# A change to a kernel

A Trainium2 kernel in raw Bass. Each change is traced through the code before it is run; then its result is given, and at the end why.

## The inputs

From the reference program:

~~~python
kernel_name = 'mk_adj_preln_d4_adj_r2_d4a346'
~~~

The reference program's inputs, by name, type and shape:

~~~text
x: float32 [4096, 128]
adj: float32 [4096, 4096]
L0_gnn_weight: float32 [128, 128]
L0_gnn_bias: float32 [128]
L1_gnn_weight: float32 [256, 128]
L2_gnn_W: float32 [128, 128]
L3_gnn_W1: float32 [128, 128]
L3_gnn_b1: float32 [128]
L3_gnn_W2: float32 [128, 128]
L3_gnn_b2: float32 [128]
~~~

## The kernel

This version passes the check below. Parts that the changes do not touch are left out, as marked.

~~~python
import numpy as np
import concourse.bass as bass
from concourse import mybir
from contextlib import ExitStack
F32, BF16, F8, I32, U32 = (mybir.dt.float32, mybir.dt.bfloat16, mybir.dt.float8e4, mybir.dt.int32,
                           mybir.dt.uint32)
F32R = mybir.dt.float32r
ALU = mybir.AluOpType
ACT = mybir.ActivationFunctionType
AX = mybir.AxisListType.X
ts, ds = bass.ts, bass.ds
P = 128
G = 4
# ... lines 14 to 16 left out
MIN_DENOMINATOR = 1e-10
DISTANCE_EPS = 1e-10
# ... lines 19 to 30 stand in the diff
def program(nc, x, adj, w0, b0, w1, w2, w31, b31, w32, b32, out):
    N, F = x.shape
    NT = N // P
    NG = NT // G
# ... lines 35 to 38 left out
    with ctx:
        def sb(name, shape, dt):
            return ctx.enter_context(nc.sbuf_tensor(name, shape, dt))
        def sem(name):
# ... lines 43 to 48 stand in the diff
            spare = shared.enter_context(nc.sbuf_tensor("partsA", [P, NT * FW], BF16))
        ring3 = sb("adj_ring", [P, RING - 1, G, G * P], F32R)
        sb("ring_end", [P, (NT * FW * 2 - (RING - 1) * G * G * P * 4) // 4], F32)
        partsA = spare[:, :].rearrange("p (t w) -> p t w", t=NT)
        partsB = sb("partsB", [P, NT, FW], BF16)
# ... lines 54 to 66 stand in the diff
        gsc = sb("gsc", [P, G, FE], F32)
        rem = sb("rem", [P, G, FE], F32)
# ... lines 69 to 72 left out
        tmp = sb("tmp", [P, G, F], F32)
# ... lines 74 to 79 left out
        ident = sb("ident", [P, P], F32)
        identb = sb("identb", [P, P], BF16)
        tri = sb("tri", [P, P], BF16)
        diag_code = sb("diag_code", [P, P], BF16)
        code_row = sb("code_row", [P, P], F32)
# ... lines 85 to 89 left out
        blank = sb("blank_rows", [P, LIST], F32)
        blank_now = sb("blank_rows_now", [P, G, LIST], F32)
        cand = sb("cand", [P, NT, 8], F32)
        relu_junk = cand[:, :, :].rearrange("p b k -> p (b k)").bitcast(BF16).rearrange("p (q f) -> p q f", q=G)
        rest = sb("rest", [P, NT * 7], F32)
        rest2 = sb("rest2", [P, NT * 7], F32)
# ... lines 96 to 113 stand in the diff
        general_mask, general_cap = hT[:, 0:64], hT[:, 64:128]
        general_new, general_acc = hn[:, 0, :], hn[:, 1, :]
        ss = sb("ss", [P, 2, G], F32)
# ... lines 117 to 122 stand in the diff
        sqp = sb("sqp", [P, G, 3], BF16)
        SQT = first[:, :, :, :].bitcast(BF16).rearrange("p a b i -> p (a b i)")
# ... lines 125 to 127 left out
        TI, S = (spare[:, at + k * 2 * NT * TOP:at + (k + 1) * 2 * NT * TOP].bitcast(dt)
                     .rearrange("p (t k) -> p t k", k=TOP) for k, dt in ((0, I32), (1, F32)))
# ... lines 130 to 138 left out
        bank = [ctx.enter_context(nc.psum_tensor(f"bank{i}", [P, 512], F32)) for i in range(8)]
# ... lines 140 to 145 stand in the diff
        s_w0 = sem("first_weights_loaded")
        s_cleared = sem("floor_and_slots_cleared")
        s_blank = sem("blank_rows_stored")
# ... lines 149 to 159 left out
        s_gsc = sem("operand_ready")
# ... lines 161 to 169 left out
        s_code_used = sem("codes_used")
        s_list = sem("list_chain")
        s_prod = sem("product_in_psum")
        s_agg = sem("product_taken")
        s_lprod = sem("layer_product_in_psum")
        s_sum = sem("layer_product_taken")
        s_post = sem("post_chain")
        s_feat = sem("features_stored")
        s_deg = sem("degree_chain")
        s_found1 = sem("firsts_counted")
        s_found = sem("lists_counted")
        s_upto = sem("slot_sums_ready")
        s_counted = sem("list_counts_ready")
        s_list_idx = sem("list_indices_chain")
        s_listT = sem("list_counts_transposed")
        s_long = sem("longest_chain")
        s_missing = sem("control_in_psum")
        s_flag = sem("flag_ready")
# ... lines 188 to 195 left out
        s_fp_used = sem("first_features_taken")
        s_idx = sem("indices_staged")
# ... lines 198 to 204 stand in the diff
        s_slot = sem("ring_slot_used")
# ... lines 206 to 241 left out
        waited = {k: sem(f"{k}_has_waited") for k in ("pe", "act", "dve", "pool")}
        block = ctx.enter_context(nc.Block())
        class Count:
            def __init__(self, base):
                self.base, self.k = base, 0
            def up(self):
                self.k += 1
# ... lines 249 to 254 stand in the diff
                      + [(0, 6), (1, 6), (0, 7), (1, 7)])
# ... lines 256 to 266 left out
        def widen_waits(eng, g, c, who, fresh=False):
# ... lines 268 to 271 left out
            eng.sem_inc(waited[who], 1)
# ... lines 273 to 278 left out
        def grp(t, g):
            return t[:, ds(g * G, G)]
# ... lines 281 to 285 left out
        def _(sp):
# ... lines 287 to 318 left out
            for q in range(G):
                sp.wait_ge(s_stored[q], 16 * NG)
# ... lines 321 to 324 left out
            for q in range(G):
                sp.wait_ge(s_code, 8 * (NT - G + q + 1))
                load_panel(0, q)
            sp.wait_ge(s_feat, 16 * NG)
            sp.wait_ge(s_flag, 1)
            short = sp.value_load(control[0:1, 0:1], min_val=0, max_val=1 << 24)
            with sp.If(short > 0):
                with sp.Fori(0, NT) as t:
                    with sp.Fori(0, N // 64) as c:
                        m = t * (N // 64) + c
                        sp.wait_ge(s_gen_used, m + 1)
                        sp.dma_start(general_mask[:, :], adj[ts(t, P), ts(c, 64)]).then_inc(s_gen_m, 16)
# ... lines 337 to 346 stand in the diff
                             .rearrange("q p n -> p q n")).then_inc(s_piece[c], 16)
            for ps in range(1, 4):
                if ps == 3:
                    for c in range(NG):
                        sp.wait_ge(s_lprod, (2 * NG - 1) * G + c // 2 + 1)
                        load_piece(0, c)
                    for g, c in FIRST_PAIR:
                        wait_widened(sp, g, c)
                        load_piece(g + 1, c) if g == 0 else load_piece(2, c)
                    with sp.Fori(3, NG) as g:
                        for c in range(NG):
                            wait_widened(sp, g - 1, c)
                            load_piece(g, c)
                def turn(g, peeled):
                    for q in range(G):
                        if peeled and ps == 1:
                            sp.wait_ge(s_tri, 8 * (NT - G + q + 1))
                        elif peeled and ps == 3:
                            wait_widened(sp, NG - 1, 2 * q)
                            wait_widened(sp, NG - 1, 2 * q + 1)
# ... lines 367 to 372 stand in the diff
        def _(pe):
            pe.wait_ge(s_const, 8)
            pe.wait_ge(s_w0, 16)
            def aux_transposes(s, g):
# ... lines 377 to 379 left out
                for q in range(G):
                    i = pe.transpose(psT[:, q * P:(q + 1) * P], hn[:, q, :], ident[:, :])
                i.then_inc(s_hTp, 1)
            def aux_products(s, g):
                pe.wait_ge(s_hT, g + s * NG + 1)
                pe.wait_ge(s_gsc, g + SPLIT_OF_PREP[s] * NG + 1)
# ... lines 386 to 436 left out
            pe.wait_ge(s_code_used, 8 * NT + 4)
            def tri_chunk(g, q, c):
# ... lines 439 to 441 left out
                pe.sem_inc(waited["pe"], 1)
# ... lines 443 to 458 stand in the diff
                t = g * G + q
                for c in range(c0, c1):
                    pe.wait_ge(s_first, 8 * t + c + 3)
                    pe.wait_ge(s_fp_used, 8 * t + c + 1)
                    pe.sem_inc(waited["pe"], 1)
# ... lines 464 to 471 left out
                    elif q + 1 < G:
# ... lines 473 to 481 stand in the diff
                if not first_group:
# ... lines 483 to 489 left out
            def blocks(u, q, j0, j1):
                w = WIDTH[u]
                for j in range(j0, j1):
                    of_block = parts_of[u][:, j, :].rearrange("p (k f) -> p k f", k=3)[:, :, 0:w]
                    i = pe.matmul(bank[q][:, 0:3 * w], panel[:, q, j, :], of_block if w < FE else parts_of[u][:, j, :],
                                  start=(j == 0), stop=(j == NT - 1))
                return i
            def product(u, g, q, ps, j0=0, j1=NT):
                if j0 == 0:
                    pe.wait_ge(s_load[q], 16 * (g + ps * NG + 1))
# ... lines 500 to 623 left out
        def _(act):
# ... lines 625 to 685 left out
            act.wait_ge(s_deg, 3)
            act.activation(DSTD[:, :], DEG[:, :], ACT.Sqrt).then_inc(s_sstd, 1)
            def firsts(g, q, c0=0, c1=8):
                t = g * G + q
                for c in range(c0, c1):
                    act.wait_ge(s_tri, 8 * t + c + 1)
                    act.sem_inc(waited["act"], 1)
                    act.activation(first[:, q % 2, c * BPB:(c + 1) * BPB, :].rearrange("p b i -> p (b i)"),
                                   bank[2 + c % 2][:, :], ACT.Relu, saturate=False).then_inc(s_first, 1)
            def after(u, s, g, more=None):
                hT_of(s, g)
                if s in (1, 3):
                    side_of(s, g)
# ... lines 699 to 717 stand in the diff
                            std_of(1, g - 1)
# ... lines 719 to 721 left out
                    if q == 0 and not (peeled or second):
# ... lines 723 to 729 left out
            turn(1, False, True)
# ... lines 731 to 738 stand in the diff
                act.wait_ge(s_hw, g + 2 * NG + 1)
                for q in range(G):
                    i = act.activation(sq_junk[:, q, :], psW[:, q * P:(q + 1) * P], ACT.Square,
# ... lines 742 to 880 left out
            with act.Fori(0, NG // 2) as h:
                for r in range(2):
                    g = h * 2 + r
                    act.wait_ge(s_fin, g + 1)
                    act.dma_start(out[ds(g * G * P, G * P), :].rearrange("(t p) f -> p t f", p=P),
# ... lines 886 to 889 left out
        def _(pool):
            pool.iota(blank[:, :], pattern=[[0, LIST * P // BLANKS], [P, BLANKS // P]], base=0,
                      channel_multiplier=1, allow_small_or_imprecise_dtypes=True).then_inc(s_const, 1)
            pool.memset(ident[:, :], 0.0).then_inc(s_const, 1)
            pool.wait_ge(s_const, 2)
            pool.affine_select(out=ident[:, :], in_=ident[:, :], compare_op=ALU.not_equal, fill=1.0, base=0,
                               pattern=[[-1, P]], channel_multiplier=1).then_inc(s_const, 1)
            pool.iota(code_row[:, :], pattern=[[-1, P]], base=P, channel_multiplier=0,
# ... lines 898 to 904 stand in the diff
            pool.memset(ones3[:, :], 1.0)
            pool.memset(gsc[:, :, F:FE], 1.0).then_inc(s_const, 1)
            pool.wait_ge(s_const, 4)
            pool.tensor_copy(identb[:, :], ident[:, :]).then_inc(s_const, 1)
            pool.tensor_tensor(diag_code[:, :], ident[:, :], code_row[:, :], ALU.mult).then_inc(s_const, 1)
            pool.affine_select(out=tri[:, :], in_=ident[:, :], compare_op=ALU.is_ge, fill=-1.0, base=0,
                               pattern=[[-1, P]], channel_multiplier=1).then_inc(s_const, 1)
            pool.affine_select(out=ones3[:, :], in_=ones3[:, :], compare_op=ALU.is_ge, fill=0.0, base=2,
                               pattern=[[0, P]], channel_multiplier=-1).then_inc(s_const, 1)
            pool.sem_inc(s_rem, 1)
            pool.sem_inc(s_found1, 1)
            def remainder(u, g):
                pool.wait_ge(s_p0, g + u * NG + 1)
                pool.tensor_tensor(rem[:, :, :], gsc[:, :, :], part(u, g, 0), ALU.subtract).then_inc(s_rem, 1)
            def part2(u, g):
                m = g + THIRD[u] * NG
                pool.wait_ge(s_p1, m + 1)
                pool.tensor_tensor(part(u, g, 2), rem[:, :, :], part(u, g, 1), ALU.subtract).then_inc(s_parts, 1)
                pool.wait_ge(s_parts, m + 1)
# ... lines 924 to 932 stand in the diff
                remainder(0, g)
            part2(0, NG - 1)
# ... lines 935 to 945 stand in the diff
                pool.sem_inc(waited["pool"], 1)
                pool.tensor_scalar(found[:, q, 0:NT], cand[:, :, 0], 0.0, None, ALU.is_gt).then_inc(s_found1, 1)
                pool.wait_ge(s_list, 5 * (t + 1))
                pool.sem_inc(waited["pool"], 1)
                pool.tensor_scalar(found[:, q, NT:NT + LIST], listed[:, q, :], 0.0, None, ALU.is_gt).then_inc(s_found, 1)
            def turn(g, peeled):
                if not peeled:
                    pool.wait_ge(s_counted, 2 * g)
                for q in range(G):
# ... lines 955 to 957 left out
                    if q == 2 and not peeled:
# ... lines 959 to 981 stand in the diff
            def gathers(g, q):
                t = g * G + q
# ... lines 984 to 1003 stand in the diff
            with pool.Fori(0, NG) as g:
                split(3, g)
            def low(u, g):
                pool.wait_ge(s_p0, g + u * NG + 1)
                pool.tensor_tensor(halves[:, ds(g * G, G), 1, :], gsc[:, :, 0:F],
                                   halves[:, ds(g * G, G), 0, :].bitcast(F32), ALU.subtract).then_inc(s_rem, 1)
# ... lines 1010 to 1028 left out
            def last_gathers(g, q):
                t = NT + g * G + q
                pool.wait_ge(s_gath_used, t + 1)
                pool.tensor_copy(idx_now[:, q % 2, 0:TOP], TI[:, ds(g * G + q, 1), :].rearrange("p a k -> p (a k)")
                                 ).then_inc(s_idx, 1)
                pool.wait_ge(s_idx, t + 1)
                pool.sem_inc(waited["pool"], 1)
                for k in range(TOP):
                    pool.indirect_dma_start(gath[:, q % 2, k, :], None, g2_dram,
                                            bass.IndirectOffsetOnAxis(idx_now[:, q % 2, k:k + 1], axis=0)
# ... lines 1039 to 1043 left out
        def _(dve):
# ... lines 1045 to 1056 stand in the diff
                return B[k][:, :].unsqueeze(1).to_broadcast([P, G, F])
            def normalise(s, g):
# ... lines 1059 to 1064 left out
                dve.sem_inc(waited["dve"], 1)
# ... lines 1066 to 1077 left out
            def operand(s, g):
# ... lines 1079 to 1081 left out
                ps = psW[:, :].rearrange("p (q f) -> p q f", q=G)
# ... lines 1083 to 1086 left out
            def turn(g, peeled):
# ... lines 1088 to 1091 left out
                dve.tensor_copy(xg[:, :, :], grp(X, g)).then_inc(s_x, 1)
# ... lines 1093 to 1097 left out
            def take_product(u, T, q):
                dve.wait_ge(s_lprod, T + 1)
                w = WIDTH[u]
                dve.tensor_reduce(agg[:, q, 0:w], bank[q][:, 0:3 * w].rearrange("p (k f) -> p f k", k=3),
                                  axis=AX, op=ALU.add).then_inc(s_sum, 1)
            LSTEPS = 5
            def list_max(g, q, k, first_group=False):
                t = g * G + q
# ... lines 1106 to 1112 stand in the diff
                    dve.scalar_tensor_tensor(rest2[:, :], rest[:, :], listed[:, q, 7:8], rest[:, :],
                                             ALU.is_lt, ALU.mult).then_inc(s_list, 1)
                if k == 2:
                    dve.sem_inc(waited["dve"], 1)
                    dve.max(listed[:, q, 8:16], rest2[:, :]).then_inc(s_list, 1)
            def layer0_sum(g):
                dve.tensor_copy(grp(DEG, g), agg[:, :, F]).then_inc(s_deg_taken, 1)
                dve.tensor_tensor(tmp[:, :, :], agg[:, :, 0:F], bias3("b0"), ALU.add).then_inc(s_post, 1)
            def layer0_out(g, first_group):
                gsc_free(1, g)
                if not first_group:
                    dve.wait_ge(s_feat, 16 * g)
                dve.wait_ge(s_post, 2 * g + 1)
                dve.tensor_scalar(gsc[:, :, 0:F], tmp[:, :, :], 0.0, None, ALU.max).then_inc(s_post, 1)
            def count_found(g):
                dve.wait_ge(s_found, (g + 1) * G)
                dve.sem_inc(waited["dve"], 1)
# ... lines 1130 to 1132 left out
            def lists(g, q, peeled, second):
# ... lines 1134 to 1158 left out
                dve.tensor_reduce(agg[:, q, :], bank[q % 2][:, 0:FW].rearrange("p (k f) -> p f k", k=3),
                                  axis=AX, op=ALU.add).then_inc(s_agg, 1)
# ... lines 1161 to 1167 left out
                dve.tensor_tensor(r3, r3, cand[:, :, 1:8], ALU.add).then_inc(s_list, 1)
            def turn(g, peeled, second=False):
                for q in range(G):
                    lists(g, q, peeled, second)
# ... lines 1172 to 1177 left out
            dve.wait_ge(s_agg, NT + 2)
            layer0_sum(NG - 1)
            layer0_out(NG - 1, False)
            dve.wait_ge(s_post, 2 * NG)
# ... lines 1182 to 1213 stand in the diff
                CH = N // 64
                feats = rows[:, :, :].rearrange("p a (j f) -> p (a j) f", f=F)
                with dve.Fori(0, NT) as t:
                    dve.memset(general_acc[:, :], 0.0).then_inc(s_gen, 1)
                    with dve.Fori(0, CH) as c:
# ... lines 1219 to 1226 left out
                        dve.tensor_tensor(feats, feats, general_cap[:, :].unsqueeze(2).to_broadcast([P, 64, F]),
                                          ALU.min).then_inc(s_gen, 1)
                        dve.wait_ge(s_gen, k + 2)
                        dve.tensor_reduce(general_new[:, :], feats.rearrange("p j f -> p f j"), axis=AX,
# ... lines 1231 to 1235 left out
                        dve.sem_inc(s_gen_used, 1)
                    dve.tensor_copy(wide[:, ds(t, 1), :].rearrange("p a f -> p (a f)"), general_acc[:, :]
                                    ).then_inc(s_gen, 1)
# ... lines 1239 to 1267 stand in the diff
                c = Count(2 * NG + g * 3 + 1)
                dve.tensor_tensor(agg[:, :, 0:F], agg[:, :, 0:F], per_row(grp(NOROW, g)), ALU.add).then_inc(s_post, 1)
                dve.wait_ge(s_post, c.up())
                dve.tensor_tensor(xg[:, :, :], grp(X, g), agg[:, :, 0:F], ALU.add).then_inc(s_x, 1)
                dve.tensor_tensor(grp(X, g), grp(X, g), agg[:, :, 0:F], ALU.add).then_inc(s_post, 1)
                dve.wait_ge(s_post, c.up())
                normalise(1, g)
            def remainder(g):
                dve.wait_ge(s_p0, g + 2 * NG + 1)
                dve.tensor_tensor(rem[:, :, :], gsc[:, :, :], part(2, g, 0), ALU.subtract).then_inc(s_rem, 1)
            def part2(g):
                dve.wait_ge(s_p1, g + 2 * NG + 1)
                dve.tensor_tensor(part(2, g, 2), rem[:, :, :], part(2, g, 1), ALU.subtract).then_inc(s_parts, 1)
            def turn(g, peeled, second=False, last=False):
                firsts_max(g, 0, 0, peeled)
                if not (peeled or second):
                    remainder(g - 2)
                if not peeled:
                    pooled(0 if second else g - 1, G - 1, (g, 1))
                firsts_max(g, 0, 1)
# ... lines 1288 to 1293 stand in the diff
                firsts_max(g, 1, 1)
                if not peeled:
                    pool_post(g - 1)
# ... lines 1297 to 1302 stand in the diff
                    operand(1, g - 1)
                firsts_max(g, 3, 1)
            turn(0, True)
            turn(1, False, second=True)
# ... lines 1307 to 1609 left out
~~~

## The check

Each version is built for the chip and then run in the instruction-level simulator with its race detector on. The run must end, and the outputs must be finite and agree with the reference within bounds. A version can fail by a data race, a semaphore race, a deadlock, NaN or inf, wrong values, a read of memory that it has not written, or a refusal by the build. The simulator fills memory that was never written with NaN and refuses most reads of bytes that still belong to an earlier tile.

## Change 1, to the kernel above

~~~diff
--- before.py
+++ after.py
@@ -19,12 +19,15 @@
 SLOPE = 0.1
 TOP = 4
 LIST = 16
-BASE = 8
+MAIN = 6
+OVER = LIST - MAIN
+FIRSTS = 8
+BASE = 10
 BLANKS = 1024
 RING = 4
 ON_POOL = (1, 4, 7)
 ON_ACT = (0, 2, 3, 5, 6)
-MORE = (9, 10, 11, 12, 13, 14, 16)
+MORE = (11, 12, 13, 14, 16)
 FLT_MAX = float(np.finfo(np.float32).max)
 BALL_CLIP = float(np.float32(1.0) - np.float32(BALL_EPS))
 ARTANH_CLIP = float(0.5 * np.log((1.0 + BALL_CLIP) / (1.0 - BALL_CLIP)))
@@ -43,6 +46,7 @@
             return ctx.enter_context(nc.semaphore(name))
         adjT_dram = nc.dram_tensor("adjT_panels", (NT, P, NT * P // 2), BF16).ap()
         feat_dram = nc.dram_tensor("pool_features", (N + BLANKS, F), F32).ap()
+        over_dram = nc.dram_tensor("overflow_maxima", (N + BLANKS, F), F32).ap()
         g2_dram = nc.dram_tensor("last_features", (N, F), F32).ap()
         X = sb("X", [P, NT, F], F32)
         with ExitStack() as shared:
@@ -54,13 +58,19 @@
         side = sb("side", [P, NT, F], F32)
         with ExitStack() as shared:
             rows = shared.enter_context(nc.sbuf_tensor("rows", [P, 2, N], F32))
+        over_sel = rows[:, 0, 0:NT * P // 2].bitcast(BF16).rearrange("p (t s) -> p t s", t=NT)
+        over_rows = rows[:, 1, :].rearrange("p (t f) -> p t f", t=NT)
         halves = sb("layer_halves", [P, NT, 2, F], F32R)
+        rec = (side[:, :, :].rearrange("p t f -> p (t f)")[:, 0:NT * (OVER + 1)].bitcast(BF16)
+               .rearrange("p (t k w) -> p t k w", t=NT, k=2))
         panel = sb("panel", [P, G, NT, P], F8)
         first = sb("first", [P, 2, NT, P], F8)
         wide = sb("wide", [P, NT, F], F32)
         zT = wide[:, :, :].rearrange("p t f -> p (t f)")
         with ExitStack() as shared:
             gath = shared.enter_context(nc.sbuf_tensor("gath", [P, 2, LIST + 8, F], F32))
+        over_gath = gath[:, 0, MAIN + FIRSTS:MAIN + FIRSTS + OVER, :]
+        over_max = gath[:, 1, MAIN + FIRSTS, :]
         ring1 = sb("adj_ring_last", [P, G, G * P], F32R)
         wideT = sb("product_turned", [P, 2, G * P], F32)
         sb("gath_end", [P, 2 * (LIST + 8) * F - (G + 2) * G * P], F32)
@@ -96,18 +106,25 @@
         listed = sb("listed", [P, G, LIST], F32)
         found = sb("found", [P, G, NT + LIST], F32)
         IDX = sb("IDX", [P, NT, LIST], I32)
-        idx_now = sb("idx_now", [P, 2, LIST], I32)
+        idx_now = sb("idx_now", [P, 2, MAIN], I32)
+        is_over = sb("row_overflows", [P, NT], BF16)
+        over_before = sb("overflows_before", [P, NT], BF16)
+        ones_bf = sb("ones_bf", [P, P], BF16)
+        over_pos = rest2[:, 0:NT]
+        group_longest = rest2[:, NT:NT + NG]
+        over_blank = rest2[:, 64:64 + NG * (OVER + 1)].rearrange("p (g k) -> p g k", g=NG)
+        over_idx = rest[:, 0:NG * (OVER + 1)].bitcast(I32).rearrange("p (g k) -> p g k", g=NG)
+        over_now = rest[:, 128:128 + OVER + 1].bitcast(I32)
         DEG = sb("DEG", [P, NT], F32)
         FOUND = sb("FOUND", [P, NT], F32)
-        missing = sb("missing", [P, NT], F32)
+        missing = sb("missing", [P, 2, NT], F32)
         missing_n = sb("missing_n", [P, 1], F32)
         LISTN = sb("LISTN", [P, NT], F32)
         list_idx = sb("list_idx", [P, G, LIST], I32)
-        level = sb("level", [NT, 3, len(MORE)], F32)
-        longest = sb("longest", [NT, 2], F32)
-        upto = sb("upto", [NT, NT], F32)
-        parity = sb("parity", [NT, NT], I32)
-        control = sb("control", [1, 1 + 2 * NT], I32)
+        level = sb("level", [NG, 3, len(MORE)], F32)
+        longest = sb("longest", [NG, 2], F32)
+        upto = sb("upto", [NG, NG], F32)
+        control = sb("control", [1, 1 + 2 * NG], I32)
         NOROW = sb("NOROW", [P, NT], F32)
         DSTD = sb("DSTD", [P, NT], F32)
         DINV = sb("DINV", [P, NT], F32)
@@ -117,6 +134,7 @@
         nn = sb("nn", [P, 2, G], F32)
         v = [sb(f"v{i}", [P, G], F32) for i in range(16)]
         SQ = sb("SQ", [P, NT], F32)
+        row_code = SQ
         sqg = sb("sqg", [P, G], F32)
         sqh = sb("sqh", [P, G], F32)
         sqr = sb("sqr", [P, G], F32)
@@ -140,6 +158,7 @@
         psT, psW = bank[6], bank[7]
         pool_bank = [bank[0], bank[1], bank[4], bank[5]]
         psV = psT
+        over_ps = psW[:, 2 * P:2 * P + NG * (OVER + 1)]
         sq_junk = bank[4][:, :].rearrange("p (q f) -> p q f", q=G)
         s_loaded = sem("inputs_loaded")
         s_first_rows = sem("first_rows_loaded")
@@ -198,7 +217,18 @@
         s_gath = [sem(f"rows_gathered{i}") for i in range(2)]
         s_gath2 = [sem(f"nearest_gathered{i}") for i in range(2)]
         s_gath_used = sem("gathered_used")
-        s_max = sem("maxima_taken")
+        s_max_post = sem("overflow_joined")
+        s_over = sem("overflow_chain")
+        s_prefix = sem("overflow_prefix_in_psum")
+        s_sel = sem("overflow_selection_ready")
+        s_rec = sem("overflow_records_in_psum")
+        s_over_idx = sem("overflow_indices_chain")
+        s_over_now = sem("overflow_indices_staged")
+        s_over_gath = sem("overflow_rows_gathered")
+        s_over_max = sem("overflow_maxima_ready")
+        s_over_clear = sem("overflow_slots_cleared")
+        s_over_stored = sem("overflow_maxima_stored")
+        s_over_rows = sem("overflow_maxima_loaded")
         s_piece = [sem(f"piece_loaded{c}") for c in range(NG)]
         s_wide_act = sem("ring_slot_ready_act")
         s_wide_pool = sem("ring_slot_ready_pool")
@@ -249,6 +279,7 @@
                 return self.base + self.k
         parts_of = {0: partsA, 1: partsB, 2: partsA, 3: partsB, 4: partsA, 5: partsB}
         WIDTH = {0: FE, 2: F, 3: FE, 4: F, 5: F}
+        ISTEPS_OF_LIST = 11
         SPLIT_OF_PREP = {0: 0, 1: 2, 2: 3, 3: 4}
         THIRD = {0: 0, 1: 1, 2: 2, 3: 3, 5: 4}
         FIRST_PAIR = ([(0, c) for c in range(6)] + [(1, c) for c in range(6)]
@@ -337,10 +368,16 @@
                         sp.dma_start(rows[:, :, :].rearrange("p a n -> p (a n)"),
                                      feat_dram[ts(c, 64), :].rearrange("j f -> (j f)").partition_broadcast(P)
                                      ).then_inc(s_gen_f, 16)
+            def load_overflow(g):
+                sp.wait_ge(s_over_stored, 16 * (g + 1))
+                sp.dma_start(grp(over_rows, g),
+                             over_dram[ds(g * G * P, G * P), :].rearrange("(t p) f -> p t f", p=P)
+                             ).then_inc(s_over_rows, 16)
             with sp.Fori(1, NG) as g:
                 for q in range(G):
                     sp.wait_ge(s_tri, 8 * (g * G + q - G + 1))
                     load_panel(g, q)
+                load_overflow(g - 1)
             def load_piece(g, c):
                 sp.dma_start(piece[:, c, :, :].bitcast(BF16),
                              adjT_dram[ds(g * G, G), :, c * (G * P // 2):(c + 1) * (G * P // 2)]
@@ -367,6 +404,8 @@
                         else:
                             sp.wait_ge(s_lprod, (g + (ps - 1) * NG) * G + q - G + 1)
                         load_panel(g, q)
+                    if peeled and ps == 1:
+                        load_overflow(NG - 1)
                 turns(sp, turn)
             sp.wait_ge(s_g2, 16 * NG)
         @block.tensor
@@ -443,16 +482,19 @@
                 pe.matmul(bank[2 + c % 2][:, :], tri[:, :],
                           panel[:, q, c * BPB:(c + 1) * BPB, :].rearrange("p b i -> p (b i)"),
                           start=True, stop=True).then_inc(s_tri, 1)
-            pe.wait_ge(s_counted, 2 * NG)
-            pe.transpose(psW[0:NT, 0:P], LISTN[:, :], ident[:, :]).then_inc(s_listT, 1)
+            pe.wait_ge(s_counted, 2 * NG + 1)
+            pe.transpose(psW[0:NG, 0:P], group_longest[:, :], ident[:, :]).then_inc(s_listT, 1)
+            pe.wait_ge(s_list_idx, ISTEPS_OF_LIST * NG)
+            pe.matmul(bank[0][:, 0:NT], tri[:, :], is_over[:, :], start=True, stop=False)
+            pe.matmul(bank[0][:, 0:NT], ones_bf[:, :], over_before[:, :], start=False, stop=True).then_inc(s_prefix, 1)
             tri_chunk(0, 0, 0)
             tri_chunk(0, 0, 1)
             pe.wait_ge(s_deg, 3)
             pe.wait_ge(s_long, 5)
-            pe.wait_ge(s_upto, 3)
+            pe.wait_ge(s_upto, 2)
             pe.matmul(psT[0:1, 0:1], missing_n[:, 0:1], ones_col[:, 0:1], start=True, stop=True)
-            pe.matmul(psT[0:1, 1:1 + NT], longest[:, 0:1], ident[0:NT, 0:NT], start=True, stop=True)
-            pe.matmul(psT[0:1, 1 + NT:1 + 2 * NT], longest[:, 1:2], upto[:, :], start=True, stop=True
+            pe.matmul(psT[0:1, 1:1 + NG], longest[:, 0:1], ident[0:NG, 0:NG], start=True, stop=True)
+            pe.matmul(psT[0:1, 1 + NG:1 + 2 * NG], longest[:, 1:2], upto[:, :], start=True, stop=True
                       ).then_inc(s_missing, 1)
             pparts = parts_of[1]
             def firsts(g, q, last, c0=0, c1=NT // BPB):
@@ -473,9 +515,20 @@
                         tri_chunk(g, q + 1, c + 2 - NT // BPB)
                     elif not last:
                         tri_chunk(g + 1, 0, c + 2 - NT // BPB)
+            def overflow_records():
+                pe.wait_ge(s_sel, 1)
+                for g in range(NG):
+                    for q in range(G):
+                        for k in range(2):
+                            i = pe.matmul(over_ps[:, g * (OVER + 1):(g + 1) * (OVER + 1)], over_sel[:, g * G + q, :],
+                                          rec[:, g * G + q, k, :], start=(q == 0 and k == 0),
+                                          stop=(q == G - 1 and k == 1))
+                i.then_inc(s_rec, 1)
             def pool_turn(g, first_group, last):
                 for q in range(3):
                     firsts(g, q, last)
+                    if first_group and q == 0:
+                        overflow_records()
                 if not first_group:
                     aux_transposes(1, g - 1)
                 firsts(g, 3, last, 0, 2)
@@ -699,19 +752,16 @@
                 if more:
                     more(g)
                 split(u, g)
-            def clear(g, q):
-                t = g * G + q
-                act.wait_ge(s_max, t + 1)
-                act.activation(gath[:, q % 2, BASE:LIST, :].rearrange("p k f -> p (k f)"),
+            def clear(g):
+                act.wait_ge(s_over_max, g + 1)
+                act.activation(over_gath[:, BASE - MAIN:, :].rearrange("p k f -> p (k f)"),
                                ones_col[:, 0:1].to_broadcast([P, (LIST - BASE) * F]), ACT.Copy, scale=0.0
-                               ).then_inc(s_gath_used, 1)
+                               ).then_inc(s_over_clear, 1)
             def turn(g, peeled, second=False):
                 for q in range(G):
                     firsts(g, q, 0, 2)
-                    if q >= 2:
-                        clear(g, q - 2)
-                    elif not peeled:
-                        clear(0 if second else g - 1, q + 2)
+                    if q == 0 and not peeled:
+                        clear(0 if second else g - 1)
                     firsts(g, q, 2, 4)
                     if not peeled:
                         if q == 2:
@@ -731,8 +781,6 @@
             with act.Fori(2, NG) as g:
                 turn(g, False)
             part1(2, NG - 2)
-            clear(NG - 1, 2)
-            clear(NG - 1, 3)
             std_of(1, NG - 1)
             after(2, 1, NG - 1)
             def ball_in(g):
@@ -898,7 +946,11 @@
                       allow_small_or_imprecise_dtypes=True)
             pool.iota(block_code[:, :, :], pattern=[[-P, NT], [0, 7]], base=N - P, channel_multiplier=0,
                       allow_small_or_imprecise_dtypes=True)
-            pool.iota(parity[:, :], pattern=[[1, NT]], base=0, channel_multiplier=1)
+            pool.iota(row_code[:, :], pattern=[[P, NT]], base=-N, channel_multiplier=1,
+                      allow_small_or_imprecise_dtypes=True)
+            pool.memset(ones_bf[:, :], 1.0)
+            pool.memset(over_before[:, :], 0.0)
+            pool.memset(upto[:, :], 16.0).then_inc(s_upto, 1)
             pool.memset(eps_ln[:, :], LN_EPS)
             pool.memset(eps_dist[:, :], DISTANCE_EPS)
             pool.memset(ones_col[:, :], 1.0)
@@ -924,9 +976,13 @@
             def split(u, g):
                 remainder(u, g)
                 part2(u, g)
-            pool.wait_ge(s_upto, 2)
+            pool.wait_ge(s_upto, 1)
             pool.affine_select(out=upto[:, :], in_=upto[:, :], compare_op=ALU.is_ge, fill=0.0, base=0,
-                               pattern=[[1, NT]], channel_multiplier=-1).then_inc(s_upto, 1)
+                               pattern=[[1, NG]], channel_multiplier=-1).then_inc(s_upto, 1)
+            pool.tensor_copy(rec[:, :, 0, OVER], row_code[:, :]).then_inc(s_over_idx, 1)
+            pool.wait_ge(s_over_idx, 1)
+            pool.tensor_tensor(rec[:, :, 1, OVER], row_code[:, :], rec[:, :, 0, OVER], ALU.subtract
+                               ).then_inc(s_over_idx, 1)
             remainder(0, 0)
             with pool.Fori(1, NG) as g:
                 part2(0, g - 1)
@@ -935,11 +991,12 @@
             for k, (k0, k1) in enumerate(zip((BASE,) + MORE, MORE)):
                 pool.memset(level[:, 0, k:k + 1], float(k0))
                 pool.memset(level[:, 1, k:k + 1], float(k1 - k0))
-            pool.memset(gath[:, :, BASE:LIST, :], 0.0).then_inc(s_cleared, 1)
+            pool.memset(over_gath[:, BASE - MAIN:, :], 0.0).then_inc(s_cleared, 1)
             pool.memset(wide[:, :, :], 0.0).then_inc(s_cleared, 1)
             pool.wait_ge(s_cleared, 2)
             pool.dma_start(feat_dram[N:N + BLANKS, :].rearrange("(k p) f -> p k f", p=P),
                            wide[:, 0:BLANKS // P, :]).then_inc(s_blank, 16)
+            pool.dma_start(over_dram[0:N, :].rearrange("(t p) f -> p t f", p=P), wide[:, :, :]).then_inc(s_blank, 16)
             def count_lists(g, q):
                 t = g * G + q
                 pool.wait_ge(s_code_used, 8 * (t + 1) + 4)
@@ -959,23 +1016,33 @@
                         part2(1, g - 1)
                 pool.tensor_scalar(blank_now[:, :, :], listed[:, :, :], 0.0, None, ALU.is_equal
                                    ).then_inc(s_list_idx, 1)
-                pool.wait_ge(s_list_idx, 5 * g + 1)
+                pool.wait_ge(s_list_idx, ISTEPS_OF_LIST * g + 1)
                 pool.tensor_tensor(blank_now[:, :, :], blank_now[:, :, :],
                                    blank[:, :].unsqueeze(1).to_broadcast([P, G, LIST]), ALU.mult
                                    ).then_inc(s_list_idx, 1)
-                pool.wait_ge(s_list_idx, 5 * g + 2)
+                pool.wait_ge(s_list_idx, ISTEPS_OF_LIST * g + 2)
                 pool.tensor_tensor(blank_now[:, :, :], blank_now[:, :, :], listed[:, :, :], ALU.subtract
                                    ).then_inc(s_list_idx, 1)
-                pool.wait_ge(s_list_idx, 5 * g + 3)
+                pool.wait_ge(s_list_idx, ISTEPS_OF_LIST * g + 3)
                 pool.sem_inc(waited["pool"], 1)
                 pool.tensor_scalar(list_idx[:, :, :], blank_now[:, :, :], 1.0, float(N), ALU.mult, ALU.add
                                    ).then_inc(s_list_idx, 1)
-                pool.wait_ge(s_list_idx, 5 * g + 4)
+                pool.wait_ge(s_list_idx, ISTEPS_OF_LIST * g + 4)
                 pool.tensor_copy(grp(IDX, g), list_idx[:, :, :]).then_inc(s_list_idx, 1)
-                pool.wait_ge(s_list_idx, 5 * g + 5)
+                recs = grp(rec, g)
+                pool.tensor_copy(recs[:, :, 0, 0:OVER], blank_now[:, :, MAIN:LIST]).then_inc(s_list_idx, 1)
+                pool.wait_ge(s_list_idx, ISTEPS_OF_LIST * g + 6)
+                pool.tensor_tensor(recs[:, :, 1, 0:OVER], blank_now[:, :, MAIN:LIST], recs[:, :, 0, 0:OVER],
+                                   ALU.subtract).then_inc(s_list_idx, 1)
+                pool.tensor_copy(grp(is_over, g), found[:, :, NT + MAIN]).then_inc(s_list_idx, 1)
+                for q in range(1, G):
+                    pool.wait_ge(s_list_idx, ISTEPS_OF_LIST * g + 7 + q)
+                    pool.tensor_tensor(over_before[:, ds(g * G + q, 1)], over_before[:, ds(g * G + q - 1, 1)],
+                                       is_over[:, ds(g * G + q - 1, 1)], ALU.subtract).then_inc(s_list_idx, 1)
+                pool.wait_ge(s_list_idx, ISTEPS_OF_LIST * (g + 1))
             turns(pool, turn)
             split(1, NG - 1)
-            pool.wait_ge(s_blank, 16)
+            pool.wait_ge(s_blank, 32)
             pool.wait_ge(s_feat, 16 * NG)
             pool.wait_ge(s_loaded, 16 * 9)
             pool.wait_ge(s_flag, 1)
@@ -984,20 +1051,41 @@
                 pool.wait_ge(s_idx, t + 1)
                 pool.wait_ge(s_gath_used, t + 1)
                 pool.sem_inc(waited["pool"], 1)
-                for k in range(BASE):
+                for k in range(MAIN):
                     pool.indirect_dma_start(gath[:, q % 2, k, :], None, feat_dram,
                                             bass.IndirectOffsetOnAxis(idx_now[:, q % 2, k:k + 1], axis=0)
                                             ).then_inc(s_gath[q % 2], 16)
-                longest_list = pool.value_load(control[0:1, ds(t + 1, 1)], min_val=0, max_val=LIST)
+            def gather_overflow(k):
+                pool.indirect_dma_start(over_gath[:, k - MAIN, :], None, feat_dram,
+                                        bass.IndirectOffsetOnAxis(over_now[:, k - MAIN:k - MAIN + 1], axis=0)
+                                        ).then_inc(s_over_gath, 16)
+            def overflow_gathers(g):
+                pool.wait_ge(s_over_idx, 2 + 5)
+                pool.wait_ge(s_over_stored, 16 * g)
+                pool.wait_ge(s_over_clear, g + 1)
+                pool.sem_inc(waited["pool"], 1)
+                pool.tensor_copy(over_now[:, :], over_idx[:, ds(g, 1), :].rearrange("p a k -> p (a k)")
+                                 ).then_inc(s_over_now, 1)
+                pool.wait_ge(s_over_now, g + 1)
+                pool.sem_inc(waited["pool"], 1)
+                for k in range(MAIN, BASE):
+                    gather_overflow(k)
+                longest_list = pool.value_load(control[0:1, ds(g + 1, 1)], min_val=0, max_val=LIST)
                 for k0, k1 in zip((BASE,) + MORE, MORE):
                     with pool.If(longest_list > k0):
                         for k in range(k0, k1):
-                            pool.indirect_dma_start(gath[:, q % 2, k, :], None, feat_dram,
-                                                    bass.IndirectOffsetOnAxis(idx_now[:, q % 2, k:k + 1], axis=0)
-                                                    ).then_inc(s_gath[q % 2], 16)
+                            gather_overflow(k)
+            def store_overflow(g):
+                pool.wait_ge(s_over_max, g + 1)
+                pool.sem_inc(waited["pool"], 1)
+                pool.indirect_dma_start(over_dram, bass.IndirectOffsetOnAxis(over_now[:, OVER:OVER + 1], axis=0),
+                                        over_max, None).then_inc(s_over_stored, 16)
             def turn(g, peeled):
                 for q in range(G):
                     gathers(g, q)
+                    if q == 1:
+                        overflow_gathers(g)
+                store_overflow(g)
             with pool.Fori(0, NG) as g:
                 turn(g, False)
             pool.wait_ge(s_parts, 3 * NG)
@@ -1045,12 +1133,9 @@
             V = [t[:, :] for t in v]
             dve.wait_ge(s_const, 8)
             dve.wait_ge(s_first_rows, 16)
-            for s, k in ((s_gsc, 1), (s_agg, 2), (s_sum, 4), (s_code_used, 4), (s_fp_used, 4), (s_gath_used, 2),
+            for s, k in ((s_gsc, 1), (s_agg, 2), (s_sum, 4), (s_code_used, 4), (s_fp_used, 4), (s_gath_used, 2), (s_over_clear, 1),
                          (s_keyused, 2), (s_gen_used, 1)):
                 dve.sem_inc(s, k)
-            dve.tensor_scalar(parity[:, :], parity[:, :], 1, None, ALU.bitwise_and).then_inc(s_upto, 1)
-            dve.wait_ge(s_upto, 1)
-            dve.tensor_scalar(upto[:, :], parity[:, :], -16.0, 16.0, ALU.mult, ALU.add).then_inc(s_upto, 1)
             def per_row(t2, width=F):
                 return t2.unsqueeze(2).to_broadcast([P, G, width])
             def bias3(k):
@@ -1106,7 +1191,7 @@
                 dve.wait_ge(s_list, LSTEPS * t + 2 + k)
                 if k == 0:
                     if q == 0 and not first_group:
-                        dve.wait_ge(s_list_idx, 5 * g)
+                        dve.wait_ge(s_list_idx, ISTEPS_OF_LIST * g)
                     dve.sem_inc(waited["dve"], 1)
                     dve.max(listed[:, q, 0:8], rest[:, :]).then_inc(s_list, 1)
                 if k == 1:
@@ -1182,32 +1267,40 @@
             dve.wait_ge(s_deg_taken, NG)
             dve.sem_inc(s_gsc, 1)
             count_found(NG - 1)
-            dve.wait_ge(s_list_idx, 5 * NG)
+            dve.wait_ge(s_counted, 2 * NG)
+            dve.tensor_reduce(group_longest[:, :], LISTN[:, :].rearrange("p (g q) -> p g q", q=G), axis=AX, op=ALU.max
+                              ).then_inc(s_counted, 1)
+            dve.wait_ge(s_list_idx, ISTEPS_OF_LIST * NG)
             for q in range(2):
-                dve.tensor_copy(idx_now[:, q, :], IDX[:, q, :]).then_inc(s_idx, 1)
+                dve.tensor_copy(idx_now[:, q, :], IDX[:, q, 0:MAIN]).then_inc(s_idx, 1)
             dve.wait_ge(s_cleared, 2)
-            dve.wait_ge(s_blank, 16)
+            dve.wait_ge(s_blank, 32)
             dve.wait_ge(s_deg_taken, NG)
-            dve.wait_ge(s_counted, 2 * NG)
             dve.wait_ge(s_listT, 1)
-            dve.tensor_reduce(longest[:, 0:1], psW[0:NT, 0:P], axis=AX, op=ALU.max).then_inc(s_long, 1)
+            dve.tensor_reduce(longest[:, 0:1], psW[0:NG, 0:P], axis=AX, op=ALU.max).then_inc(s_long, 1)
             dve.wait_ge(s_long, 1)
-            dve.tensor_tensor(level[:, 2, :], longest[:, 0:1].to_broadcast([NT, len(MORE)]), level[:, 0, :],
+            dve.tensor_tensor(level[:, 2, :], longest[:, 0:1].to_broadcast([NG, len(MORE)]), level[:, 0, :],
                               ALU.is_gt).then_inc(s_long, 1)
             dve.wait_ge(s_long, 2)
             dve.tensor_tensor(level[:, 2, :], level[:, 2, :], level[:, 1, :], ALU.mult).then_inc(s_long, 1)
             dve.wait_ge(s_long, 3)
             dve.tensor_reduce(longest[:, 1:2], level[:, 2, :], axis=AX, op=ALU.add).then_inc(s_long, 1)
             dve.wait_ge(s_long, 4)
-            dve.tensor_scalar(longest[:, 1:2], longest[:, 1:2], float(BASE), None, ALU.add).then_inc(s_long, 1)
-            dve.tensor_tensor(missing[:, :], DEG[:, :], FOUND[:, :], ALU.subtract).then_inc(s_deg, 1)
+            dve.tensor_scalar(longest[:, 1:2], longest[:, 1:2], float(BASE - MAIN), None, ALU.add).then_inc(s_long, 1)
+            dve.wait_ge(s_prefix, 1)
+            dve.scalar_tensor_tensor(over_pos[:, :], bank[0][:, 0:NT], 2.0, is_over[:, :], ALU.subtract, ALU.mult
+                                     ).then_inc(s_over, 1)
+            dve.tensor_tensor(missing[:, 0, :], DEG[:, :], FOUND[:, :], ALU.subtract).then_inc(s_deg, 1)
+            dve.wait_ge(s_over, 1)
+            dve.tensor_scalar(missing[:, 1, :], over_pos[:, :], -P - 0.5, None, ALU.is_lt).then_inc(s_over, 1)
             dve.tensor_scalar(NOROW[:, :], DEG[:, :], 0.0, -FLT_MAX, ALU.is_equal, ALU.mult).then_inc(s_deg, 1)
             dve.wait_ge(s_deg, 2)
-            dve.tensor_reduce(missing_n[:, :], missing[:, :], axis=AX, op=ALU.add).then_inc(s_deg, 1)
+            dve.wait_ge(s_over, 2)
+            dve.tensor_reduce(missing_n[:, :], missing[:, :, :].rearrange("p a t -> p (a t)"), axis=AX, op=ALU.add).then_inc(s_deg, 1)
             dve.wait_ge(s_sstd, 1)
             dve.reciprocal(DINV[:, :], DSTD[:, :]).then_inc(s_deg, 1)
             dve.wait_ge(s_missing, 1)
-            dve.tensor_copy(control[:, :], psT[0:1, 0:1 + 2 * NT]).then_inc(s_flag, 1)
+            dve.tensor_copy(control[:, :], psT[0:1, 0:1 + 2 * NG]).then_inc(s_flag, 1)
             dve.wait_ge(s_flag, 1)
             short = dve.value_load(control[0:1, 0:1], min_val=0, max_val=1 << 24)
             with dve.If(short > 0):
@@ -1239,29 +1332,58 @@
                     dve.wait_ge(s_gen, (t + 1) * (4 * CH + 2))
             dve.wait_ge(s_deg, 4)
             dve.wait_ge(s_feat, 16 * NG)
+            dve.scalar_tensor_tensor(over_sel, code_row[:, :].unsqueeze(1).to_broadcast([P, NT, P]), -1.0,
+                                     over_pos[:, :].unsqueeze(2).to_broadcast([P, NT, P]), ALU.mult, ALU.is_equal
+                                     ).then_inc(s_sel, 1)
+            def overflow_indices():
+                over_ps3 = over_ps.rearrange("p (g k) -> p g k", g=NG)
+                c = Count(2)
+                dve.wait_ge(s_rec, 1)
+                dve.tensor_scalar(over_blank[:, :, :], over_ps3, 0.0, None, ALU.is_equal).then_inc(s_over_idx, 1)
+                dve.wait_ge(s_over_idx, c.up())
+                dve.tensor_tensor(over_blank[:, :, :], over_blank[:, :, :],
+                                  blank[:, 0:OVER + 1].unsqueeze(1).to_broadcast([P, NG, OVER + 1]), ALU.mult
+                                  ).then_inc(s_over_idx, 1)
+                dve.wait_ge(s_over_idx, c.up())
+                dve.tensor_tensor(over_blank[:, :, :], over_ps3, over_blank[:, :, :], ALU.add).then_inc(s_over_idx, 1)
+                dve.wait_ge(s_over_idx, c.up())
+                dve.tensor_scalar(over_blank[:, :, :], over_blank[:, :, :], float(N), None, ALU.add
+                                  ).then_inc(s_over_idx, 1)
+                dve.wait_ge(s_over_idx, c.up())
+                dve.tensor_copy(over_idx[:, :, :], over_blank[:, :, :]).then_inc(s_over_idx, 1)
             def firsts_max(g, q, half, first_two=False):
                 t = g * G + q
                 if half == 0 and not first_two:
-                    dve.wait_ge(s_max, t - 1)
+                    dve.wait_ge(s_gath_used, t + 1)
                 for c in range(4 * half, 4 * half + 4):
                     dve.wait_ge(s_fp, 8 * t + c + 1)
-                    dve.tensor_reduce(gath[:, q % 2, LIST + c, :],
+                    dve.tensor_reduce(gath[:, q % 2, MAIN + c, :],
                                       pool_bank[c % 4][:, :].rearrange("p (b f) -> p f b", b=BPB),
                                       axis=AX, op=ALU.max).then_inc(s_fp_used, 1)
             def stage(g, q):
-                dve.tensor_copy(idx_now[:, q % 2, :], IDX[:, ds(g * G + q, 1), :].rearrange("p a k -> p (a k)")
+                dve.tensor_copy(idx_now[:, q % 2, :], IDX[:, ds(g * G + q, 1), 0:MAIN].rearrange("p a k -> p (a k)")
                                 ).then_inc(s_idx, 1)
             def pooled(g, q, following):
                 t = g * G + q
-                gathered = dve.value_load(control[0:1, ds(t + 1 + NT, 1)], min_val=16 * BASE, max_val=16 * LIST * NT)
                 dve.wait_ge(s_fp_used, 8 * (t + 1) + 4)
-                dve.wait_ge(s_gath[q % 2], gathered)
-                dve.tensor_reduce(tmp[:, q, :], gath[:, q % 2, :, :].rearrange("p k f -> p f k"), axis=AX,
-                                  op=ALU.max).then_inc(s_max, 1)
+                dve.wait_ge(s_gath[q % 2], 16 * MAIN * (g * 2 + q // 2 + 1))
+                dve.tensor_reduce(tmp[:, q, :], gath[:, q % 2, 0:MAIN + FIRSTS, :].rearrange("p k f -> p f k"), axis=AX,
+                                  op=ALU.max).then_inc(s_gath_used, 1)
                 if following is not None:
                     stage(*following)
+            def overflow_maxima(g):
+                gathered = dve.value_load(control[0:1, ds(g + 1 + NG, 1)], min_val=16 * (BASE - MAIN),
+                                          max_val=16 * OVER * NG)
+                dve.wait_ge(s_over_stored, 16 * g)
+                dve.wait_ge(s_over_gath, gathered)
+                dve.sem_inc(waited["dve"], 1)
+                dve.tensor_reduce(over_max, over_gath.rearrange("p k f -> p f k"), axis=AX, op=ALU.max
+                                  ).then_inc(s_over_max, 1)
             def pool_floor(g):
-                dve.wait_ge(s_max, (g + 1) * G)
+                dve.wait_ge(s_gath_used, (g + 1) * G + 2)
+                dve.wait_ge(s_over_rows, 16 * (g + 1))
+                dve.tensor_tensor(tmp[:, :, :], tmp[:, :, :], grp(over_rows, g), ALU.max).then_inc(s_max_post, 1)
+                dve.wait_ge(s_max_post, g + 1)
                 dve.tensor_tensor(agg[:, :, 0:F], tmp[:, :, :], grp(wide, g), ALU.max).then_inc(s_post, 1)
                 dve.wait_ge(s_post, 2 * NG + g * 3 + 1)
             def pool_post(g):
@@ -1288,6 +1410,8 @@
                 if not peeled:
                     pool_floor(g - 1)
                 firsts_max(g, 1, 0, peeled)
+                if peeled:
+                    overflow_indices()
                 if not (peeled or second):
                     part2(g - 2)
                 pooled(g, 0, (g, 2))
@@ -1297,6 +1421,7 @@
                 firsts_max(g, 2, 0)
                 pooled(g, 1, (g, 3))
                 firsts_max(g, 2, 1)
+                overflow_maxima(g)
                 firsts_max(g, 3, 0)
                 pooled(g, 2, None if last else (g + 1, 0))
                 if not peeled:
~~~

### Trace

**Step 1. The hunks in order.**
- Constants: MAIN=6, OVER=10, FIRSTS=8, BASE=10, MORE=(11,12,13,14,16).
- New DRAM `over_dram`. Views `over_sel` and `over_rows` on `rows`, `rec` on `side`, `over_gath` and `over_max` on `gath`.
- `idx_now` narrows to MAIN. New `is_over`, `over_before`, `ones_bf`, plus views on `rest` and `rest2`. `missing` doubles; `level`, `longest`, `upto` and `control` shrink to NG; `parity` goes.
- `row_code` aliases `SQ`. `over_ps` is in bank 7. Twelve semaphores replace `s_max`.
- SP: `load_overflow`. PE: group transpose, prefix matmuls in bank 0, `overflow_records`.
- ACT: one `clear` per group. Pool: constants, records (11 steps per group), overflow gathers and scatter.
- DVE: prefix position, selection, indices, `pooled`, `overflow_maxima`, `pool_floor`.

**Step 2. Shapes.** `feats` needs 2N/F=64, and FIRST_PAIR runs c to 7, so N=4096, F=128, NT=32, NG=8. `over_sel` takes 2048 fp32 words, or 4096 bf16 = 32×128. `over_rows` is 32×128. `rec` is 352 words, or 704 bf16 = 32×2×11. `over_ps` is columns 256..343. In `rest2` the views are 0..31, 32..39 and 64..151 of 224. In `rest` they are 0..87 and 128..138. All are disjoint. SBUF: +64+64+256+128, less `parity` 128, `upto` 96, `control` 192, `idx_now` 80 and some of `level`; no growth.

**Step 3. Do aliases collide?** `rows` was freed, so `halves` (also 32 KiB) lies over it. The printed `low` writes `halves` after `pool.wait_ge(s_parts, 3 * NG)`, past the pooling phase. `gath` slot 0 rows 16..23 are `wideT`'s bytes, and the early memset now hits rows 18..23. Printed piece loads occur at `ps == 3`; `wideT`'s uses are left out. `rec` lies in `side` group 0. ACT's `side_of(1, 0)` follows `hT_of`, fed by `aux_transposes(1, 0)`, which PE issues in turn 1 after `overflow_records`; matmuls complete in order. That alias holds.

**Step 4. Pool record chain.** Increments per group: equal, mult, subtract, list_idx, IDX (5), hi (6), lo (7), is_over (8), three prefixes (9 to 11). The lo step waits 11g+6; the prefixes wait 11g+8, +9, +10; the end waits 11(g+1). `list_max` waits `ISTEPS_OF_LIST * g` before rewriting `listed`. Values reach 4096 in magnitude, and a bf16 high part leaves at most five bits, so hi+lo is exact. The row code goes into column OVER before this, in the same form.

**Step 5. Is the rank right?** `tri[p,i]` is -1 for p<i, 1 at p=i and 0 above. Its product is is_over minus earlier rows in the tile; `ones_bf` with `over_before` subtracts earlier tiles of the group. Minus 2, times is_over: -(rank+1). `-code_row` is -(128-i), so rank r selects slot 127-r. Non-overflow rows hold 0 and match none. Rank 128 gives -129 < -128.5 and raises the missing count, which starts the general path.

**Step 6. PSUM bits and banks.** The prefix has start, then stop, on one range. Records start anew per group; a new start clears bits of the bank, but earlier groups are complete, so their data stays. Bank 0: could PE's first product overwrite it before `over_pos` reads it, since `s_fp_used` begins at 4? PE first passes `wait_ge(s_deg, 3)`, and `missing_n` gives the third increment after DVE's wait `s_over` 2. Covered. Bank 0's older reader: PE waits `s_counted` 17, which DVE gives after `s_agg` NT+2. Bank 7's `longest` reader is covered by `s_long` 5. Its later rewriting needs group 0's normalise, after DVE waited for the last PSUM read in `overflow_indices`. No instruction takes two PSUM inputs.

**Step 7. Indices.** Counts are 2 from Pool, then DVE waits 3,4,5,6 and reaches 7; Pool waits 7. An empty slot sums to 0 and becomes N+blank. Column OVER gives N+256+p, unique per partition and under N+1024. A legitimate blank 0 is replaced by another blank row; harmless. The Trainium skill's DMA page wants unique scatter indices in one DMA; real row codes are unique, so this holds.

**Step 8. Control.** `level` has five columns for five MORE entries. Gathers are 4 plus steps; a longest of 15 gives 4+1+1+1+1+2=10, matching the `If` ladder. `upto[p,i]` is 16 for p≤i, so the counts are cumulative: 64 minimum, 1280 maximum. `s_upto` reaches 2, as PE waits.

**Step 9. gath slots.** Firsts write rows 6..13; the reduce reads 0..13. `over_gath` is slot 0 rows 14..23, `over_max` slot 1 row 14. `s_gath_used` starts at 2. t=2 waits 3, after pooled(0,0). t=4 waits 5, after pooled(0,2). t=5 waits 6, after pooled(0,3), which turn 1 issues first. The gather wait is 96·(2g+q//2+1): t=0 96, t=2 192, t=31 1536. After pooling the count is 34, and `last_gathers` needs 33 and 34, as with the removed `clear`.

**Step 10. Overflow ordering.** Gathers of g wait `s_over_stored` 16g and `s_over_clear` g+1: 1 from DVE at g=0, then ACT's clear(g-1) after `s_over_max` g. This frees `over_now` and `over_gath`. `overflow_maxima` waits 16g before rewriting `over_max`. Only seven clears are needed. Can scatter g+1 race SP's load of g? Scatter g+1 waits `s_over_max` g+2, and DVE issued that after `pool_floor(g)` waited `s_over_rows` 16(g+1). Ordered. Both zero-fill DMAs are awaited by `s_blank` 32, and loads read rows below N only, all filled.

**Step 11. A cycle?** Turn 0: DVE gives `s_sel`, PE does firsts(0,0), then records, then firsts(0,1); DVE does q0 and q1's first half, then waits `s_rec`. Pool has issued gathers 0 and 1 and awaits 7. DVE reaches it before pooled(0,0). Middle: DVE's maxima of g needs Pool after gathers(g,1), which needs pooled(g-1,3), in turn g beforehand. Store g-1 follows gathers(g-1,3), staged by pooled(g-1,1). SP blocks in load_overflow(g-1) with all panels of g loaded, and `pool_floor(g-1)` needs firsts(g,0) only. Last: the load of group 7 comes in pass 1's peeled turn, after the last `s_tri`. No cycle.

**Step 12. rows reuse.** DVE writes `over_sel` after `s_flag` and the general branch; panels were loaded only after SP's `s_stored` waits, so the early users precede. `code_row` and `ones_bf` precede through `s_const` and `s_list_idx`.

**Step 13. Weighing.** No printed line fails. The riskiest access is the scatter beside SP's load, closed by `dve.wait_ge(s_over_rows, 16 * (g + 1))`. Unseen users of `wideT`, `side` or `SQ` remain the doubt. The forecast is a pass.

Verdict before the run: it passes the check (chance of passing: 75 in 100).

### Result

The version passed the check. It also gave the right result on a Trainium2 chip.

## Why change 1 passed

A near version failed with a data race:

~~~text
PsumBankConflict: PSUM bank conflict (core 0): DVE READ(bank7) and the earlier PE WRITE(bank7) both use PSUM bank 7, partitions 0-31, and nothing orders them: the earlier instruction is PE instruction #3139 and engine DVE is only synchronized with PE instructions through #3137.
Prior Instruction I-1896 :  PE Matmult out=[dt.float32@bank7_set+128:[[512, 128], [1, 32]]] in=[dt.bfloat16@overflows_before_set:[[32, 128], [1, 32]], dt.bfloat16@ones_bf_set:[[128, 128], [1, 128]]] start_tensor_calc=False stop_tensor_calc=True tile_size=(128, 128) tile_position=(0, 0)  update:S[overflow_prefix_in_psum]++1
[cut]
~~~

From that version to this one:

~~~diff
--- before.py
+++ after.py
@@ -486,6 +486,6 @@
             pe.transpose(psW[0:NG, 0:P], group_longest[:, :], ident[:, :]).then_inc(s_listT, 1)
             pe.wait_ge(s_list_idx, ISTEPS_OF_LIST * NG)
-            pe.matmul(psW[:, P:P + NT], tri[:, :], is_over[:, :], start=True, stop=False)
-            pe.matmul(psW[:, P:P + NT], ones_bf[:, :], over_before[:, :], start=False, stop=True).then_inc(s_prefix, 1)
+            pe.matmul(bank[0][:, 0:NT], tri[:, :], is_over[:, :], start=True, stop=False)
+            pe.matmul(bank[0][:, 0:NT], ones_bf[:, :], over_before[:, :], start=False, stop=True).then_inc(s_prefix, 1)
             tri_chunk(0, 0, 0)
             tri_chunk(0, 0, 1)
@@ -1289,5 +1289,5 @@
             dve.tensor_scalar(longest[:, 1:2], longest[:, 1:2], float(BASE - MAIN), None, ALU.add).then_inc(s_long, 1)
             dve.wait_ge(s_prefix, 1)
-            dve.scalar_tensor_tensor(over_pos[:, :], psW[:, P:P + NT], 2.0, is_over[:, :], ALU.subtract, ALU.mult
+            dve.scalar_tensor_tensor(over_pos[:, :], bank[0][:, 0:NT], 2.0, is_over[:, :], ALU.subtract, ALU.mult
                                      ).then_inc(s_over, 1)
             dve.tensor_tensor(missing[:, 0, :], DEG[:, :], FOUND[:, :], ALU.subtract).then_inc(s_deg, 1)
~~~

The easiest place to break was the overlap of PE's prefix matmuls with DVE's `dve.tensor_reduce(longest[:, 0:1], psW[0:NG, 0:P], ...)`. That read's last wait on PE is for `s_listT` 1, which the transpose gives. PE then goes on to the prefix after `s_list_idx`, with no wait for the read.

The near version wrote the prefix to `psW[:, P:P + NT]`, other columns of bank 7. Its message names PE #3139, the matmul that updates `overflow_prefix_in_psum`, and says DVE is synchronized only through #3137, likely the transpose. It prints no operands for the DVE read; the `longest` reduce is likely, since the prefix's own reader waits `s_prefix` 1.

The rule is the skill's: two engines must be ordered per PSUM bank and 32-partition quadrant, disjoint columns included. The message applies it to bank 7, partitions 0-31.

Here `pe.matmul(bank[0][:, 0:NT], ...)` leaves bank 7 to the reader. Bank 0's earlier reads precede `pe.wait_ge(s_counted, 2 * NG + 1)`, its new read follows `s_prefix`, and `pe.wait_ge(s_deg, 3)` precedes the later products. PE's next printed bank 7 writes, the records, come after `pe.wait_ge(s_long, 5)` and `s_sel`.

The trace in hindsight. The forecast was right. Step 6 decided it: it ordered both sides of bank 0 and tied the bank 7 `longest` reader to `s_long` 5. It did not say that moving the prefix out of bank 7 is what makes this enough, and step 13 ranked the scatter as riskier.

Step 11 is false in "`pool_floor(g-1)` needs firsts(g,0) only": it also waits `s_gath_used` 4g+2, so for `pooled(g-1,3)`, and `s_over_rows` 16g, so for the store and load of group g-1. No cycle follows.

Steps 3 and 13 left users of `wideT`, `side` and `SQ` open because lines are left out. The simulator found no fault there, and the separate chip run gave the right result.

To carry over. When a change adds matmuls just after a transpose that another engine reads, check whether they write the same PSUM bank and quadrant before that read is waited for; separate columns do not order the two engines.
